# A change to a kernel

A Trainium2 kernel in raw Bass. Each change is traced through the code before it is run; then its result is given, and at the end why.

## The inputs

From the reference program:

~~~python
kernel_name = 'mk_xattn_ffn_d1_seqx_r4_563f42'
~~~

The reference program's inputs, by name, type and shape:

~~~text
x: float32 [8, 256, 256]
ctx_1024: float32 [8, 256, 256]
L0_xattn_igate_w: float32 [8, 768]
L0_xattn_igate_b: float32 [8]
L0_xattn_fgate_w: float32 [8, 768]
L0_xattn_fgate_b: float32 [8]
L0_xattn_ln_scale: float32 [256]
L0_ffn_Wr: float32 [256, 8]
L0_ffn_br: float32 [8]
L0_ffn_W1: float32 [8, 256, 1024]
L0_ffn_b1: float32 [8, 1024]
L0_ffn_W2: float32 [8, 1024, 256]
L0_ffn_b2: float32 [8, 256]
~~~

## The kernel

This version passes the check below. Parts that the changes do not touch are left out, as marked.

~~~python
from contextlib import ExitStack
import concourse.bass as bass
from concourse import mybir
ALU = mybir.AluOpType
ACT = mybir.ActivationFunctionType
AX_X = mybir.AxisListType.X
F32 = mybir.dt.float32
F32R = mybir.dt.float32r
BF16 = mybir.dt.bfloat16
U32 = mybir.dt.uint32
P = 128
MASKED = -1.0e30
DROPPED = 1.0e6
LN_EPS = 1e-5
NORM_EPS = 1e-6
class Link:
    def __init__(self, engine, sem):
        self.engine, self.sem, self.n = engine, sem, 0
    def __call__(self, instruction):
        instruction.then_inc(self.sem, 1)
        self.n += 1
        self.engine.wait_ge(self.sem, self.n)
def build_program(nc, x, ctx, igate_w, igate_b, fgate_w, fgate_b, ln_scale, Wr, br, W1, b1, W2, b2, out):
    NBATCH, S, D = x.shape
    NH = igate_w.shape[0]
    DH = D // NH
    E, _, HID = W1.shape
    N = NBATCH * S
    NT = N // P
    HALVES = S // P
    KC = D // P
    HPC = P // DH
    BH = NBATCH * NH
    CAP = N * 2 // E
    TT = CAP // P
    HJ = HID // P
    DV = DH + 1
    SCALE = float(DH) ** -0.5
    OW = P // 2
    VPAD = OW - DV + 1
    LDG = 4
    NG = NT // LDG
    ROW = D + 4
    TOKEN, FIRST, GATE = D, D + 1, D + 2
    WPIECE = 2 * HID // 4
    PIECES = 2 * KC * HID // WPIECE
    assert HALVES == 2 and KC == 2 and BH == 64 and PIECES == HJ == 8 and TT == 4
# ... lines 48 to 51 left out
    slots = nc.dram_tensor("slots", [E * CAP, ROW], F32).ap()
    parts = nc.dram_tensor("parts", [3, 2, BH, S], BF16).ap()
    both = ExitStack()
    with both:
        def sem(name):
            return both.enter_context(nc.semaphore(name))
        def sb(name, shape, dt, stack=both):
            return stack.enter_context(nc.sbuf_tensor(name, shape, dt))
        def psum(name, shape):
            return both.enter_context(nc.psum_tensor(name, shape, F32))
# ... lines 62 to 65 left out
        ps_x = psum("ps_x", [P, 1024])
        ps_t, ps_r = ps_x[:, 0:512], ps_x[:, 512:1024]
        ident = sb("ident", [P, P], F32)
# ... lines 69 to 72 left out
        first = ExitStack()
        x_all = sb("x_all", [P, NT, D], F32, first)
# ... lines 75 to 83 left out
        o_sb = sb("o_sb", [P, 2, NH * DV], F32, first)
        f_sb = sb("f_sb", [P, NH * DV], F32, first)
        h_sb = sb("h_sb", [P, 2, 2, D], F32, first)
        row = sb("row", [P, 4, 2, ROW], F32, first)
        rowT = sb("rowT", [P, KC, 2 * P], F32, first)
        pad_row = sb("pad_row", [P, ROW], F32, first)
        identb = sb("identb", [P, P], BF16, first)
        mask = sb("mask", [P, 4 * P], BF16, first)
        tri = sb("tri", [P, P], F32, first)
        stri = sb("stri", [P, P], BF16, first)
        ones = sb("ones", [P, P], F32, first)
        ones_b = sb("ones_b", [P, P], BF16, first)
# ... lines 96 to 101 left out
        br_b = sb("br_b", [P, E], F32, first)
        wr_sb = sb("wr_sb", [P, KC, E], F32, first)
# ... lines 104 to 117 left out
        mv_1 = sb("mv_1", [P, 2, 2], F32, first)
        rs_1 = sb("rs_1", [P, 2], F32, first)
        den = sb("den", [P, 2, NH], F32, first)
        iota_e = sb("iota_e", [P, E], F32, first)
        token_id = sb("token_id", [P, NT], U32, first)
        logits = sb("logits", [P, 2, E], F32, first)
        top = sb("top", [P, 2, 8], F32, first)
        topi = sb("topi", [P, 2, 8], U32, first)
        topf = sb("topf", [P, 2, 2], F32, first)
        hot = sb("hot", [P, 2, 2, E], F32, first)
        sel = sb("sel", [P, 2, E], BF16, first)
        before = sb("before", [P, NT + 1, E], BF16, first)
        gdiff = sb("gdiff", [P, 2], F32, first)
        gexp = sb("gexp", [P, 2], F32, first)
        hotrank = sb("hotrank", [P, 2, 2, E], F32, first)
        rank = sb("rank", [P, 2, 2], F32, first)
        over = sb("over", [P, 2, 2], F32, first)
        slot_f = sb("slot_f", [P, 2, 2], F32, first)
        slot_i = sb("slot_i", [P, 2, 4], U32, first)
        early = ExitStack()
# ... lines 138 to 142 left out
        am = sb("am", [BH, 2, S], F32, early)
        mrow = sb("mrow", [BH, S], F32, early)
        part = [sb(f"part{k}", [BH, 2, S], BF16, early) for k in range(3)]
        stat_x = sb("stat_x", [P, NT, 6], F32, early)
        gT = sb("gT", [2 * NH, LDG * P], F32, early)
        early.close()
        decay = sb("decay", [P, 2, NH * P], F32, first)
        cmat = sb("cmat", [P, 2, NH * P], F32, first)
# ... lines 151 to 165 left out
        dve_link, pool_link, act_link = sem("dve_link"), sem("pool_link"), sem("act_link")
# ... lines 167 to 169 left out
        consts = sem("consts")
# ... lines 171 to 183 left out
            sem("log_done"), sem("exp_done"), sem("q_ready"), sem("s_done"), sem("c_ready"), sem("o_done"))
        oT_done, oT_copied = sem("oT_done"), sem("oT_copied")
        state_done, state_ready, f_done, o_taken = sem("state_done"), sem("state_ready"), sem("f_done"), sem("o_taken")
        f_taken = sem("f_taken")
        h_stats, h_rstd, h_normed, x1_ready = sem("h_stats"), sem("h_rstd"), sem("h_normed"), sem("x1_ready")
        x1_out, x1_stats, x1_rstd, row_ready = sem("x1_out"), sem("x1_stats"), sem("x1_rstd"), sem("row_ready")
        row_turned, rowT_ready = sem("row_turned"), sem("rowT_ready")
        router_done, picked, gexp_ready, placed = sem("router_done"), sem("picked"), sem("gexp_ready"), sem("placed")
        rows_out = [sem("rows_out0"), sem("rows_out1")]
# ... lines 193 to 199 left out
        w_phase = sem("w_phase")
        acc_set, acc_in, acc_ready, res_out = sem("acc_set"), sem("acc_in"), sem("acc_ready"), sem("res_out")
        UNITS = NT
        STEPS = UNITS + 9
        NSMALL = 8
        def batch_at(step, lag):
            b = (step - lag) // 2
            return b if (step - lag) % 2 == 0 and 0 <= b < NBATCH else None
        def turn_bank(t):
            bank = (ps_s, ps_s, ps_a, ps_a)[t % 4]
            return bank[:, (t % 2) * 512:(t % 2 + 1) * 512]
        def out_bank(t):
            return (ps_a[:, 0:D], ps_a[:, 512:512 + D], ps_o[:, 0:D], ps_f[:, 0:D])[t]
        block = both.enter_context(nc.Block())
        @block.sync
        def _(sp):
            for g in range(NG):
                sp.dma_start(x_all[:, g * LDG:(g + 1) * LDG, :], x_t[:, g * LDG:(g + 1) * LDG, :]).then_inc(x_in[g], 16)
                sp.dma_start(c_all[:, g * LDG:(g + 1) * LDG, :], ctx_t[:, g * LDG:(g + 1) * LDG, :]).then_inc(c_in[g], 16)
            sp.wait_ge(pad_ready, 1)
            sp.dma_start(slots.rearrange("(t p) r -> p t r", p=P),
                         pad_row[:, :].rearrange("p (a r) -> p a r", a=1).broadcast_to([P, E * TT, ROW])).then_inc(pads_out, 16)
            def load_piece(e, j):
                if e >= 1:
                    sp.wait_ge(w_lo_ready, (e - 1) * PIECES + j + 1)
                if j < PIECES // 2:
                    k, half = j // 2, j % 2
                    src = W1[e, k * P:(k + 1) * P, half * WPIECE:(half + 1) * WPIECE]
                    sp.dma_start(w_raw[:, j, :], src).then_inc(w_in[j], 16)
                else:
                    c = 2 * (j - PIECES // 2)
                    src = W2[e, c * P:(c + 2) * P, :].rearrange("(a p) d -> p a d", p=P)
                    sp.dma_start(w_raw[:, j, :].rearrange("p (a d) -> p a d", a=2), src).then_inc(w_in[j], 16)
# ... lines 233 to 245 left out
            for b in range(NBATCH):
                sp.wait_ge(x1_ready, b + 1)
                sp.dma_start(out_t[:, 2 * b:2 * b + 2, :], x_all[:, 2 * b:2 * b + 2, :]).then_inc(x1_out, 16)
            def load_expert(e):
                if e >= 2:
                    sp.wait_ge(xg_turned, e - 1)
                    sp.wait_ge(weights_ready, e - 1)
                    sp.wait_ge(res_out, 16 * TT * (e - 1))
                sp.dma_start(xg[:, e % 2, :, :], slots[e * CAP:(e + 1) * CAP, :].rearrange("(t p) r -> p t r", p=P)
                             ).then_inc(xg_in[e % 2], 16)
                if e >= 2:
                    sp.wait_ge(acc_ready, TT * (e - 1))
                sp.dma_start(b2_b[:, e % 2, :], b2[e:e + 1, :].broadcast_to([P, D])).then_inc(b2_in[e % 2], 16)
            for s in range(2):
                sp.wait_ge(rows_out[s], 64 * NBATCH // 2)
            load_expert(0)
            load_expert(1)
# ... lines 263 to 268 left out
        def _(pool):
            link = Link(pool, pool_link)
            nc.gpsimd.memset(eps_half[:, :], -0.5)
            link(nc.gpsimd.memset(ident[:, :], 0.0))
            link(nc.gpsimd.affine_select(out=ident[:, :], in_=ident[:, :], compare_op=ALU.not_equal, fill=1.0,
                                         base=0, pattern=[[-1, P]], channel_multiplier=1))
            nc.gpsimd.memset(ones_b[:, :], 1.0)
            nc.gpsimd.memset(ones[:, :], 1.0).then_inc(consts, 1)
            def rstd_x(g):
                sl = slice(g * LDG, (g + 1) * LDG)
                pool.wait_ge(x_stats, g + 1)
                link(nc.gpsimd.tensor_scalar(rs_x[:, sl], mv_x[:, sl, 1], LN_EPS, None, ALU.add))
                nc.gpsimd.tensor_tensor(rs_x[:, sl], rs_x[:, sl], eps_half[:, 0:LDG], ALU.pow).then_inc(x_rstd, 1)
            rstd_x(0)
            nc.gpsimd.memset(tri[:, :], 1.0)
# ... lines 284 to 293 left out
                                    base=1 - P, pattern=[[0, P]], channel_multiplier=1)
            nc.gpsimd.affine_select(out=mask[:, :], in_=mask[:, :], compare_op=ALU.is_ge, fill=MASKED,
                                    base=0, pattern=[[0, 4], [1, P]], channel_multiplier=-1)
            nc.gpsimd.tensor_copy(identb[:, :], ident[:, :])
            nc.gpsimd.iota(pad_row[:, TOKEN:TOKEN + 1].bitcast(U32), pattern=[[0, 1]], base=int(DROPPED),
                           channel_multiplier=0).then_inc(pad_ready, 1)
            nc.gpsimd.iota(token_id[:, :], pattern=[[P, NT]], base=0, channel_multiplier=1)
            nc.gpsimd.iota(iota_e[:, :], pattern=[[1, E]], base=0, channel_multiplier=0,
                           allow_small_or_imprecise_dtypes=True)
            nc.gpsimd.memset(before[:, 0, :], 0.0).then_inc(consts, 1)
            rstd_x(2)
            nc.gpsimd.memset(rows_l[:, :], 1.0).then_inc(rows_set, 1)
            rstd_x(3)
            nc.gpsimd.memset(rows_r[:, :], 1.0).then_inc(rows_set, 1)
            nc.gpsimd.memset(state[:, :, :, :], 0.0)
            nc.gpsimd.memset(q_diag[:, :, :, :, :], 0.0).then_inc(consts, 1)
            link(nc.gpsimd.memset(v_aug[:, :, :], 1.0))
            for g in range(NG):
                pool.wait_ge(c_in[g], 16)
                for t in range(g * LDG, (g + 1) * LDG):
                    nc.gpsimd.tensor_copy(v_aug[:, t, 0:NH * DV].rearrange("p (h n) -> p h n", h=NH)[:, :, 0:DH], c_all[:, t, :].rearrange("p (h d) -> p h d", h=NH)
                                          ).then_inc(v_ready, 1)
            def decayed_keys(b):
                if b >= 2:
                    pool.wait_ge(state_done, b - 1)
                if b == 0:
                    pool.wait_ge(factors_ready, 1)
                nc.gpsimd.tensor_tensor(kdec[:, b % 2, :].rearrange("p (h d) -> p h d", h=NH),
                                        c_all[:, 2 * b, :].rearrange("p (h d) -> p h d", h=NH),
                                        kfac[:, b * NH:(b + 1) * NH].unsqueeze(2).broadcast_to([P, NH, DH]),
                                        ALU.mult).then_inc(kdec_ready, 1)
            decayed_keys(0)
            decayed_keys(1)
            for step in range(STEPS + 1):
                if (b := batch_at(step, -3)) is not None and b >= 2:
                    decayed_keys(b)
                if (b := batch_at(step, 2)) is not None:
                    pool.wait_ge(h_stats, b + 1)
                    link(nc.gpsimd.tensor_scalar(rs_h[:, :], mv_h[:, :, 1], LN_EPS, None, ALU.add))
                    nc.gpsimd.tensor_tensor(rs_h[:, :], rs_h[:, :], eps_half[:, 0:2], ALU.pow).then_inc(h_rstd, 1)
                if (b := batch_at(step, 3)) is not None:
                    hh = h_sb[:, b % 2, :, :]
                    pool.wait_ge(h_normed, b + 1)
                    link(nc.gpsimd.tensor_tensor(hh, hh, lns[:, :].unsqueeze(1).broadcast_to([P, 2, D]), ALU.mult))
                    x1 = x_all[:, 2 * b:2 * b + 2, :]
                    nc.gpsimd.tensor_tensor(x1, hh, x1, ALU.add).then_inc(x1_ready, 1)
                if (b := batch_at(step, 4)) is not None:
                    pool.wait_ge(x1_stats, b + 1)
                    link(nc.gpsimd.tensor_scalar(rs_1[:, :], mv_1[:, :, 1], LN_EPS, None, ALU.add))
                    nc.gpsimd.tensor_tensor(rs_1[:, :], rs_1[:, :], eps_half[:, 0:2], ALU.pow).then_inc(x1_rstd, 1)
                if (b := batch_at(step, 11)) is not None:
                    pool.wait_ge(placed, b + 1)
                    if b == 0:
                        pool.wait_ge(pads_out, 16)
                    for i in range(2):
                        for k in range(2):
                            c = 2 * i + k
                            nc.gpsimd.indirect_dma_start(
                                slots, bass.IndirectOffsetOnAxis(ap=slot_i[:, b % 2, c:c + 1], axis=0),
                                row[:, b % 4, i, :], None, bounds_check=E * CAP - 1, oob_is_err=False,
                            ).then_inc(rows_out[b % 2], 16)
            pool.wait_ge(w_phase, 1)
            nc.gpsimd.memset(acc[:, :, :], 0.0).then_inc(acc_set, 1)
            pool.wait_ge(acc_set, 1)
            pool.wait_ge(x1_out, 16 * NBATCH)
            for e in range(E):
                pool.wait_ge(xg_in[e % 2], 16 * (e // 2 + 1))
                pool.wait_ge(b2_in[e % 2], 16 * (e // 2 + 1))
                if e >= 1:
                    pool.wait_ge(res_out, 16 * TT * e)
                    pool.wait_ge(res_ready, TT * e)
                for t in range(TT):
                    nc.gpsimd.indirect_dma_start(
                        acc[:, t, :], None, out_rows,
                        bass.IndirectOffsetOnAxis(ap=xg[:, e % 2, t, TOKEN:TOKEN + 1].bitcast(U32), axis=0),
                        bounds_check=N - 1, oob_is_err=False).then_inc(acc_in, 16)
                pool.wait_ge(weights_ready, e + 1)
                for t in range(TT):
                    last = nc.gpsimd.tensor_scalar(bias_w[:, t, :], b2_b[:, e % 2, :], gate_w[:, e % 2, t:t + 1], None, ALU.mult)
                link(last)
                pool.wait_ge(acc_in, 16 * TT * (e + 1))
                for t in range(TT):
                    nc.gpsimd.tensor_tensor(acc[:, t, :], acc[:, t, :], bias_w[:, t, :], ALU.add).then_inc(acc_ready, 1)
                for t in range(TT):
                    pool.wait_ge(res_ready, TT * e + t + 1)
                    nc.gpsimd.indirect_dma_start(
                        out_rows, bass.IndirectOffsetOnAxis(ap=xg[:, e % 2, t, TOKEN:TOKEN + 1].bitcast(U32), axis=0),
                        res[:, t, :], None, bounds_check=N - 1, oob_is_err=False).then_inc(res_out, 16)
            pool.wait_ge(res_out, 16 * TT * E)
        @block.scalar
        def _(act):
            link = Link(act, act_link)
            act.dma_start(gw[0:NH, :], igate_w).then_inc(small_in, 16)
            act.dma_start(gw[NH:2 * NH, :], fgate_w).then_inc(small_in, 16)
            act.dma_start(gate_b[:, 0:NH], igate_b.rearrange("(a n) -> a n", a=1).broadcast_to([P, NH])).then_inc(small_in, 16)
            act.dma_start(gate_b[:, NH:2 * NH], fgate_b.rearrange("(a n) -> a n", a=1).broadcast_to([P, NH])).then_inc(small_in, 16)
            act.dma_start(b1_raw[:, :], b1.rearrange("e (j p) -> (e j) p", p=P)).then_inc(small_in, 16)
# ... lines 391 to 393 left out
            def gates_copy(g):
                act.wait_ge(gT_done, g + 1)
                if g >= 1:
                    act.wait_ge(gates_done, g)
                nc.scalar.activation(gT[:, :], ps_r[0:2 * NH, :], ACT.Copy).then_inc(gT_copied, 1)
# ... lines 399 to 414 left out
            def diag_queries(u):
                if u == 0:
                    act.wait_ge(consts, 3)
                if u >= 2:
                    act.wait_ge(s_done, u - 1)
                for j in range(HPC):
                    last = nc.scalar.activation(q_diag[DH * j:DH * (j + 1), u % 2, :, j, :],
                                                xcT[DH * j:DH * (j + 1), u, 0:KC, :], ACT.Copy)
                    last.then_inc(q_ready, 1)
            diag_queries(0)
            for step in range(STEPS + 1):
                if step < UNITS:
                    act.wait_ge(log_done, step + 1)
                    if step >= 2:
                        act.wait_ge(c_ready, step - 1)
                    nc.scalar.activation(decay[:, step % 2, :], ps_a[:, :], ACT.Exp).then_inc(exp_done, 1)
                if step + 1 < UNITS:
                    diag_queries(step + 1)
                if (b := batch_at(step, 7)) is not None:
                    act.wait_ge(row_turned, b + 1)
                    if b >= 1:
                        act.wait_ge(router_done, b)
                    nc.scalar.activation(rowT[:, :, :], ps_t.rearrange("p (k s) -> p k s", k=KC), ACT.Copy).then_inc(rowT_ready, 1)
                if 0 <= step - 1 < UNITS:
                    act.wait_ge(oT_done, step)
# ... lines 440 to 450 left out
                            ACT.Copy).then_inc(state_ready, 1)
                if (b := batch_at(step, 10)) is not None:
                    act.wait_ge(picked, b + 1)
                    nc.scalar.activation(gexp[:, :], gdiff[:, :], ACT.Exp).then_inc(gexp_ready, 1)
                if 0 <= (j := step - 4) < PIECES:
                    act.wait_ge(w_in[j], 16)
                    nc.scalar.activation(w_hi[0][:, j, :], w_raw[:, j, :], ACT.Copy).then_inc(w_hi_ready, 1)
            def x_high(e):
                act.wait_ge(xg_turned, e + 1)
                if e >= 2:
                    act.wait_ge(ffn1_done, HJ * (e - 1))
                nc.scalar.activation(x_hi[:, e % 2, :, :], ps_x[:, :].rearrange("p (k s) -> p k s", k=KC), ACT.Copy
                                     ).then_inc(x_hi_ready, 1)
# ... lines 464 to 483 left out
        def _(dve):
            link = Link(dve, dve_link)
            for g in range(NG):
# ... lines 487 to 495 left out
                for t in tiles:
                    if t >= LDG:
                        dve.wait_ge(xc_turned, t - LDG + 1)
                    nc.vector.tensor_scalar(xn[:, t % LDG, :], x_all[:, t, :], mv_x[:, t, 0:1], rs_x[:, t:t + 1],
                                            ALU.subtract, ALU.mult).then_inc(xn_ready, 1)
                if g == 0:
                    dve.wait_ge(gw_turned, 1)
                    w = 2 * NH
                    nc.vector.tensor_copy(gw_q[:, :, :], ps_t[:, 0:2 * w].rearrange("p (k n) -> p k n", k=KC))
                    nc.vector.tensor_copy(b1_cols[:, :], ps_t[:, 6 * w:6 * w + E * HJ])
                    link(nc.vector.tensor_copy(gw_v[:, :, :], ps_t[:, 4 * w:6 * w].rearrange("p (k n) -> p k n", k=KC)))
                    nc.vector.tensor_tensor(gw_c[:, :, :], ps_t[:, 2 * w:4 * w].rearrange("p (k n) -> p k n", k=KC),
                                            gw_v[:, :, :], ALU.add).then_inc(gw_ready, 1)
            dve.wait_ge(gates_done, NG)
            dve.wait_ge(small_in, 16 * NSMALL)
            link(nc.vector.tensor_tensor(gates[:, :, :], ps_f[:, 0:NT * 2 * NH].rearrange("p (t n) -> p t n", t=NT),
                                         gate_b[:, :].unsqueeze(1).broadcast_to([P, NT, 2 * NH]), ALU.add))
            nc.vector.scalar_tensor_tensor(out=fabs[:, :, :], in0=gates[:, :, NH:2 * NH], scalar=-1.0,
                                           in1=gates[:, :, NH:2 * NH], op0=ALU.mult, op1=ALU.max).then_inc(fabs_ready, 1)
            dve.wait_ge(softplus_ready, 1)
            nc.vector.scalar_tensor_tensor(out=logf[:, :, :], in0=gates[:, :, NH:2 * NH], scalar=0.0, in1=fabs[:, :, :],
                                           op0=ALU.min, op1=ALU.subtract).then_inc(logf_ready, 1)
            dve.wait_ge(csum_done, 1)
            for i in range(2):
# ... lines 520 to 527 left out
            dve.wait_ge(a_copied, 1)
            nc.vector.tensor_tensor_scan(mrow[:, :], am[:, 0, :], am[:, 0, :], -3.0e38, ALU.max, ALU.max).then_inc(m_scanned, 1)
            dve.wait_ge(m_scanned, 1)
            link(nc.vector.tensor_scalar(am[:, 1, :], mrow[:, :], -1.0, None, ALU.mult))
            for k in range(3):
                nc.vector.tensor_copy(part[k][:, :, :], am[:, :, :]).then_inc(parts_ready, 1)
                dve.wait_ge(parts_ready, k + 1)
                if k < 2:
# ... lines 536 to 543 left out
            for step in range(STEPS + 1):
# ... lines 545 to 607 left out
                    last.then_inc(x1_stats, 1)
                if (b := batch_at(step, 5)) is not None:
                    dve.wait_ge(x1_rstd, b + 1)
                    if b >= 4:
                        dve.wait_ge(rows_out[b % 2], 64 * (b // 2 - 1))
                    for i in range(2):
                        last = nc.vector.tensor_scalar(row[:, b % 4, i, 0:D], x_all[:, 2 * b + i, :], mv_1[:, i, 0:1],
                                                       rs_1[:, i:i + 1], ALU.subtract, ALU.mult)
                    last.then_inc(row_ready, 1)
                if (b := batch_at(step, 11)) is not None:
                    dve.wait_ge(router_done, min(b + 2, NBATCH + 1))
                    link(nc.vector.tensor_tensor(hotrank[:, :, :, :], hot[:, :, :, :],
                                                 ps_r[:, 64:64 + 2 * E].rearrange("p (i e) -> p i e", i=2).unsqueeze(2)
                                                 .broadcast_to([P, 2, 2, E]), ALU.mult))
                    link(nc.vector.tensor_reduce(rank[:, :, :], hotrank[:, :, :, :], AX_X, ALU.add))
                    nc.vector.tensor_scalar(over[:, :, :], rank[:, :, :], float(CAP), DROPPED, ALU.is_ge, ALU.mult)
                    link(nc.vector.scalar_tensor_tensor(out=slot_f[:, :, :], in0=topf[:, :, :], scalar=float(CAP),
                                                        in1=rank[:, :, :], op0=ALU.mult, op1=ALU.add))
                    if b >= 2:
                        dve.wait_ge(rows_out[b % 2], 64 * (b // 2))
                    nc.vector.tensor_tensor(slot_i[:, b % 2, :].rearrange("p (i k) -> p i k", i=2), slot_f[:, :, :],
                                            over[:, :, :], ALU.add)
                    dve.wait_ge(gexp_ready, b + 1)
                    rw = row[:, b % 4, :, :]
                    link(nc.vector.tensor_scalar(gdiff[:, :], gexp[:, :], 1.0, None, ALU.add))
                    link(nc.vector.reciprocal(rw[:, :, GATE], gdiff[:, :]))
                    nc.vector.tensor_tensor(rw[:, :, GATE + 1], gexp[:, :], rw[:, :, GATE], ALU.mult)
                    nc.vector.tensor_copy(rw[:, :, FIRST], topf[:, :, 0])
                    nc.vector.tensor_copy(rw[:, :, TOKEN].bitcast(U32), token_id[:, 2 * b:2 * b + 2]).then_inc(placed, 1)
                if (b := batch_at(step, 9)) is not None:
                    dve.wait_ge(router_done, b + 1)
                    if b >= 1:
                        dve.wait_ge(gexp_ready, b)
                        dve.wait_ge(placed, b)
                    link(nc.vector.tensor_tensor(logits[:, :, :], ps_r[:, 0:2 * E].rearrange("p (i e) -> p i e", i=2),
                                                 br_b[:, :].unsqueeze(1).broadcast_to([P, 2, E]), ALU.add))
                    for i in range(2):
                        last = nc.vector.max(top[:, i, :], logits[:, i, :])
                    link(last)
                    for i in range(2):
                        last = nc.vector.max_index(topi[:, i, :], top[:, i, :], logits[:, i, :])
                    nc.vector.tensor_tensor(gdiff[:, :], top[:, :, 1], top[:, :, 0], ALU.subtract)
                    link(last)
                    link(nc.vector.tensor_copy(topf[:, :, :], topi[:, :, 0:2]))
                    link(nc.vector.tensor_tensor(hot[:, :, :, :],
                                                 iota_e[:, :].unsqueeze(1).unsqueeze(1).broadcast_to([P, 2, 2, E]),
                                                 topf[:, :, :].unsqueeze(3).broadcast_to([P, 2, 2, E]), ALU.is_equal))
                    link(nc.vector.tensor_tensor(sel[:, :, :], hot[:, :, 0, :], hot[:, :, 1, :], ALU.add))
                    link(nc.vector.tensor_tensor(before[:, 2 * b + 1, :], before[:, 2 * b, :], sel[:, 0, :], ALU.add))
                    nc.vector.tensor_tensor(before[:, 2 * b + 2, :], before[:, 2 * b + 1, :], sel[:, 1, :], ALU.add
                                            ).then_inc(picked, 1)
                if 0 <= (j := step - 5) < PIECES:
                    dve.wait_ge(w_hi_ready, j + 1)
                    nc.vector.tensor_tensor(w_lo[0][:, j, :], w_raw[:, j, :], w_hi[0][:, j, :].bitcast(F32), ALU.subtract
                                            ).then_inc(w_lo_ready, 1)
            dve.wait_ge(placed, NBATCH)
            nc.vector.memset(gate_w[:, :, :], 0.0).then_inc(w_phase, 1)
            dve.wait_ge(w_phase, 1)
            def x_low(e):
                dve.wait_ge(x_hi_ready, e + 1)
                nc.vector.tensor_tensor(x_lo[:, e % 2, :, :], ps_x[:, :].rearrange("p (k s) -> p k s", k=KC),
                                        x_hi[:, e % 2, :, :].bitcast(F32), ALU.subtract).then_inc(x_lo_ready, 1)
            def slot_weights(e):
                s = e % 2
                dve.wait_ge(xg_in[s], 16 * (e // 2 + 1))
                nc.vector.scalar_tensor_tensor(out=gate_w[:, s, :], in0=xg[:, s, :, FIRST], scalar=float(e),
                                               in1=xg[:, s, :, GATE], op0=ALU.is_equal, op1=ALU.mult)
                link(nc.vector.scalar_tensor_tensor(out=gate_2[:, s, :], in0=xg[:, s, :, FIRST], scalar=float(e),
                                                    in1=xg[:, s, :, GATE + 1], op0=ALU.not_equal, op1=ALU.mult))
                nc.vector.tensor_tensor(gate_w[:, s, :], gate_w[:, s, :], gate_2[:, s, :], ALU.add).then_inc(weights_ready, 1)
            def results(e):
                for t in range(TT):
                    if t == 0:
                        dve.wait_ge(ffn2_done, HJ * (e + 1))
                        if e >= 1:
                            dve.wait_ge(res_out, 16 * TT * e)
                    dve.wait_ge(acc_ready, TT * e + t + 1)
                    nc.vector.scalar_tensor_tensor(out=res[:, t, :], in0=out_bank(t), scalar=gate_w[:, e % 2, t:t + 1],
                                                   in1=acc[:, t, :], op0=ALU.mult, op1=ALU.add).then_inc(res_ready, 1)
            x_low(0)
            slot_weights(0)
            for g in range(E * HJ):
# ... lines 690 to 692 left out
                if e + 1 < E:
                    dve.wait_ge(w_hi_ready, PIECES * (e + 1) + j + 1)
                    nc.vector.tensor_tensor(w_lo[(e + 1) % 2][:, j, :], w_raw[:, j, :], w_hi[(e + 1) % 2][:, j, :].bitcast(F32),
                                            ALU.subtract).then_inc(w_lo_ready, 1)
# ... lines 697 to 706 left out
        def _(pe):
            mm = nc.tensor.matmul
            pe.wait_ge(consts, 1)
            w = 2 * NH
            def turn_weights():
                pe.wait_ge(small_in, 16 * NSMALL)
                for c in range(6):
                    nc.tensor.transpose(ps_t[:, c * w:(c + 1) * w], gw[:, c * P:(c + 1) * P], ident[0:w, 0:w])
                nc.tensor.transpose(ps_t[:, 6 * w:6 * w + E * HJ], b1_raw[:, :], ident[0:E * HJ, 0:E * HJ]
                                    ).then_inc(gw_turned, 1)
            def turn(t):
                pe.wait_ge(xn_ready, t + 1)
                pe.wait_ge(c_in[t // LDG], 16)
                if t >= 4:
                    pe.wait_ge(xc_copied, t - 3)
                bank = turn_bank(t)
                for k in range(KC):
                    nc.tensor.transpose(bank[:, (KC + k) * P:(KC + k + 1) * P], c_all[:, t, k * P:(k + 1) * P], ident[:, :])
                for k in range(KC):
                    last = nc.tensor.transpose(bank[:, k * P:(k + 1) * P], xn[:, t % LDG, k * P:(k + 1) * P], ident[:, :])
                last.then_inc(xc_turned, 1)
            def gate_product(g):
                pe.wait_ge(xc_copied, (g + 1) * LDG)
                if g >= 1:
                    pe.wait_ge(gT_copied, g)
                for c in range(2 * KC):
                    lhs = gw_q[:, c, :] if c < KC else gw_c[:, c - KC, :]
                    last = mm(ps_r[0:w, :], lhs, xcT[:, g * LDG:(g + 1) * LDG, c, :], start=(c == 0), stop=(c == 2 * KC - 1))
                last.then_inc(gT_done, 1)
            def gate_turn(g):
                pe.wait_ge(gT_copied, g + 1)
                for t in range(LDG):
                    last = nc.tensor.transpose(ps_f[:, (g * LDG + t) * w:(g * LDG + t + 1) * w], gT[:, t * P:(t + 1) * P],
                                               ident[0:w, 0:w])
                last.then_inc(gates_done, 1)
            for t in range(NT):
                turn(t)
                if t == 1:
                    turn_weights()
                if t == 2 * LDG - 1:
                    pe.wait_ge(gw_ready, 1)
# ... lines 748 to 754 left out
            pe.wait_ge(logf_ready, 1)
            pe.wait_ge(consts, 2)
            mm(ps_t[:, 0:NT * NH], tri[:, :], logf[:, :, :].rearrange("p t h -> p (t h)"), start=True, stop=False,
               skip_group_check=True)
            mm(ps_t[:, 0:NT * NH].rearrange("p (b i h) -> p b i h", i=2, h=NH)[:, :, 1, :], ones[:, :],
               logf[:, :, :].rearrange("p (b i) h -> p b i h", i=2)[:, :, 0, :], start=False, stop=True,
               skip_group_check=True).then_inc(csum_done, 1)
            pe.wait_ge(acol_ready, 1)
            for i in range(2):
# ... lines 764 to 770 left out
            pe.wait_ge(mtok_ready, 1)
            mm(ps_o[:, 0:BH], last_row[:, :], mtok[:, 0, :], start=True, stop=True).then_inc(ref_ready, 1)
            def log_decay(u):
                b, i = divmod(u, 2)
# ... lines 775 to 787 left out
            def scores(u):
                pe.wait_ge(q_ready, HPC * (u + 1))
                if u >= 1:
                    pe.wait_ge(c_ready, u)
                for k in range(KC):
                    last = mm(ps_s[:, k * 512:(k + 1) * 512], xcT[:, u, KC + k, :],
                              q_diag[:, u % 2, k, :, :].rearrange("p j s -> p (j s)"), start=True, stop=True)
                last.then_inc(s_done, 1)
            def attend(u):
                pe.wait_ge(c_ready, u + 1)
                pe.wait_ge(v_ready, u + 1)
                if u >= 1:
                    pe.wait_ge(oT_copied, u)
                for h in range(NH):
                    at, col = OW * (h % 2), (h // 2) * P
                    last = mm(ps_o[at:at + OW, col:col + P], v_aug[:, u, h * DV:h * DV + OW], cmat[:, u % 2, h * P:(h + 1) * P],
                              start=True, stop=True, skip_group_check=True)
                last.then_inc(oT_done, 1)
            def turn_back(u):
                pe.wait_ge(oT_copied, u + 1)
                if u >= 1:
                    pe.wait_ge(o_taken, u)
                turned = (u + 1 - 7) // 2 + 1
                if turned >= 1:
                    pe.wait_ge(rowT_ready, turned)
                for m in range(NH // 2):
                    last = nc.tensor.transpose(ps_t[:, m * P:(m + 1) * P], oT_sb[:, m * P:(m + 1) * P], ident[:, :])
                last.then_inc(o_done, 1)
            for step in range(STEPS + 1):
                if step < UNITS:
                    log_decay(step)
                if (b := batch_at(step, 7)) is not None:
                    pe.wait_ge(row_ready, b + 1)
                    if b >= 1:
                        pe.wait_ge(rowT_ready, b)
                    pe.wait_ge(o_taken, min(step - 1, UNITS))
                    for k in range(KC):
                        for i in range(2):
                            last = nc.tensor.transpose(ps_t[:, (2 * k + i) * P:(2 * k + i + 1) * P],
                                                       row[:, b % 4, i, k * P:(k + 1) * P], ident[:, :])
                    last.then_inc(row_turned, 1)
                ranked, routed = batch_at(step, 11), batch_at(step, 9)
                if ranked is not None:
                    b = ranked
                    pe.wait_ge(picked, b + 1)
                    if b >= 1:
                        pe.wait_ge(placed, b)
                    for i in range(2):
                        mm(ps_r[:, 64 + i * E:64 + (i + 1) * E], stri[:, :], sel[:, i, :], start=True, stop=False)
                        last = mm(ps_r[:, 64 + i * E:64 + (i + 1) * E], ones_b[:, :], before[:, 2 * b + i, :], start=False, stop=True)
                if routed is not None:
                    b = routed
                    pe.wait_ge(rowT_ready, b + 1)
                    if b >= 1:
                        pe.wait_ge(picked, b)
                    for i in range(2):
                        for k in range(KC):
                            last = mm(ps_r[:, i * E:(i + 1) * E], rowT[:, k, i * P:(i + 1) * P], wr_sb[:, k, :],
                                      start=(k == 0), stop=(k == KC - 1))
                if ranked is not None or routed is not None:
                    last.then_inc(router_done, 1)
                if 0 <= step - 1 < UNITS:
                    attend(step - 1)
# ... lines 851 to 854 left out
                if (b := batch_at(step, 0)) is not None:
                    pe.wait_ge(kdec_ready, b + 1)
                    pe.wait_ge(v_ready, 2 * b + 2)
                    if b >= 1:
                        pe.wait_ge(f_taken, b)
                    for k in range(KC):
                        n = HPC * DV
# ... lines 862 to 870 left out
            def turn_slots(e):
                pe.wait_ge(xg_in[e % 2], 16 * (e // 2 + 1))
                if e >= 1:
                    pe.wait_ge(x_lo_ready, e)
                else:
                    pe.wait_ge(placed, NBATCH)
                for k in range(KC):
                    for t in range(TT):
                        last = nc.tensor.transpose(ps_x[:, k * CAP + t * P:k * CAP + (t + 1) * P],
                                                   xg[:, e % 2, t, k * P:(k + 1) * P], ident[:, :])
                last.then_inc(xg_turned, 1)
# ... lines 882 to 912 left out
            LAG = 2
# ... lines 914 to 920 left out
_INS = ["x", "ctx_1024", "L0_xattn_igate_w", "L0_xattn_igate_b", "L0_xattn_fgate_w", "L0_xattn_fgate_b",
        "L0_xattn_ln_scale", "L0_ffn_Wr", "L0_ffn_br", "L0_ffn_W1", "L0_ffn_b1", "L0_ffn_W2", "L0_ffn_b2"]
_OUTS = [((8, 256, 256), "float32")]
def kernel(**inputs):
# ... lines 925 to 930 left out
    for name in _INS:
        a = _np.ascontiguousarray(inputs[name])
        arrays[f"in_{name}_dram"] = a
        args.append(nc.dram_tensor(f"in_{name}_dram", a.shape, _mybir.dt.from_np(a.dtype), kind="ExternalInput").ap())
    for i, (shape, dtype) in enumerate(_OUTS):
        dt = _mybir.dt.from_np(_np.dtype(dtype))
        args.append(nc.dram_tensor(f"out_{i}_dram", shape, dt, kind="ExternalOutput").ap())
# ... lines 938 to 942 left out
~~~

## The check

Each version is built for the chip and then run in the instruction-level simulator with its race detector on. The run must end, and the outputs must be finite and agree with the reference within bounds. A version can fail by a data race, a semaphore race, a deadlock, NaN or inf, wrong values, a read of memory that it has not written, or a refusal by the build. The simulator fills memory that was never written with NaN and refuses most reads of bytes that still belong to an earlier tile. The race detector takes semaphore waits and drains, with what follows from them, as order. Queue order serves between TensorE's matmuls and transposes, except in the row-tile case below; on another engine it does not order a compute instruction's write after an earlier compute instruction's read, whatever the distance. It also counts as data races, when nothing orders them, two engines on one PSUM bank and 32-partition quadrant, reads included; two matmuls from different row tiles of one tiling mode into one bank and quadrant; and two Pool instructions in which different Q7 cores both read or both write the same 16 partitions, the cores being counted from each operand's start partition. A wait on an engine's compute instruction covers its earlier compute instructions. Most reads of SBUF or PSUM bytes last written under another tensor's name are refused, padding included.

## Change 1, to the kernel above

~~~diff
--- before.py
+++ after.py
@@ -41,6 +41,7 @@
     LDG = 4
     NG = NT // LDG
     ROW = D + 4
+    ROWS = 5
     TOKEN, FIRST, GATE = D, D + 1, D + 2
     WPIECE = 2 * HID // 4
     PIECES = 2 * KC * HID // WPIECE
@@ -84,7 +85,7 @@
         o_sb = sb("o_sb", [P, 2, NH * DV], F32, first)
         f_sb = sb("f_sb", [P, NH * DV], F32, first)
         h_sb = sb("h_sb", [P, 2, 2, D], F32, first)
-        row = sb("row", [P, 4, 2, ROW], F32, first)
+        row = sb("row", [P, ROWS, 2, ROW], F32, first)
         rowT = sb("rowT", [P, KC, 2 * P], F32, first)
         pad_row = sb("pad_row", [P, ROW], F32, first)
         identb = sb("identb", [P, P], BF16, first)
@@ -123,12 +124,12 @@
         logits = sb("logits", [P, 2, E], F32, first)
         top = sb("top", [P, 2, 8], F32, first)
         topi = sb("topi", [P, 2, 8], U32, first)
-        topf = sb("topf", [P, 2, 2], F32, first)
-        hot = sb("hot", [P, 2, 2, E], F32, first)
+        topf = sb("topf", [P, 2, 2, 2], F32, first)
+        hot = sb("hot", [P, 2, 2, 2, E], F32, first)
         sel = sb("sel", [P, 2, E], BF16, first)
         before = sb("before", [P, NT + 1, E], BF16, first)
-        gdiff = sb("gdiff", [P, 2], F32, first)
-        gexp = sb("gexp", [P, 2], F32, first)
+        gdiff = sb("gdiff", [P, 2, 2], F32, first)
+        gexp = sb("gexp", [P, 2, 2], F32, first)
         hotrank = sb("hotrank", [P, 2, 2, E], F32, first)
         rank = sb("rank", [P, 2, 2], F32, first)
         over = sb("over", [P, 2, 2], F32, first)
@@ -144,7 +145,7 @@
         mrow = sb("mrow", [BH, S], F32, early)
         part = [sb(f"part{k}", [BH, 2, S], BF16, early) for k in range(3)]
         stat_x = sb("stat_x", [P, NT, 6], F32, early)
-        gT = sb("gT", [2 * NH, LDG * P], F32, early)
+        gT = am[0:2 * NH, :, :].rearrange("p q s -> p (q s)")
         early.close()
         decay = sb("decay", [P, 2, NH * P], F32, first)
         cmat = sb("cmat", [P, 2, NH * P], F32, first)
@@ -200,11 +201,15 @@
         w_phase = sem("w_phase")
         acc_set, acc_in, acc_ready, res_out = sem("acc_set"), sem("acc_in"), sem("acc_ready"), sem("res_out")
         UNITS = NT
-        STEPS = UNITS + 9
+        STEPS = UNITS + 10
         NSMALL = 8
         def batch_at(step, lag):
             b = (step - lag) // 2
             return b if (step - lag) % 2 == 0 and 0 <= b < NBATCH else None
+        def logits_at(b):
+            return (b % 2) * 2 * E
+        def rank_at(b):
+            return (2 + b % 2) * 2 * E
         def turn_bank(t):
             bank = (ps_s, ps_s, ps_a, ps_a)[t % 4]
             return bank[:, (t % 2) * 512:(t % 2 + 1) * 512]
@@ -270,10 +275,10 @@
             link = Link(pool, pool_link)
             nc.gpsimd.memset(eps_half[:, :], -0.5)
             link(nc.gpsimd.memset(ident[:, :], 0.0))
-            link(nc.gpsimd.affine_select(out=ident[:, :], in_=ident[:, :], compare_op=ALU.not_equal, fill=1.0,
-                                         base=0, pattern=[[-1, P]], channel_multiplier=1))
+            nc.gpsimd.affine_select(out=ident[:, :], in_=ident[:, :], compare_op=ALU.not_equal, fill=1.0,
+                                         base=0, pattern=[[-1, P]], channel_multiplier=1).then_inc(consts, 1)
             nc.gpsimd.memset(ones_b[:, :], 1.0)
-            nc.gpsimd.memset(ones[:, :], 1.0).then_inc(consts, 1)
+            nc.gpsimd.memset(ones[:, :], 1.0)
             def rstd_x(g):
                 sl = slice(g * LDG, (g + 1) * LDG)
                 pool.wait_ge(x_stats, g + 1)
@@ -294,6 +299,7 @@
                                     base=1 - P, pattern=[[0, P]], channel_multiplier=1)
             nc.gpsimd.affine_select(out=mask[:, :], in_=mask[:, :], compare_op=ALU.is_ge, fill=MASKED,
                                     base=0, pattern=[[0, 4], [1, P]], channel_multiplier=-1)
+            pool.wait_ge(consts, 1)
             nc.gpsimd.tensor_copy(identb[:, :], ident[:, :])
             nc.gpsimd.iota(pad_row[:, TOKEN:TOKEN + 1].bitcast(U32), pattern=[[0, 1]], base=int(DROPPED),
                            channel_multiplier=0).then_inc(pad_ready, 1)
@@ -341,7 +347,7 @@
                     pool.wait_ge(x1_stats, b + 1)
                     link(nc.gpsimd.tensor_scalar(rs_1[:, :], mv_1[:, :, 1], LN_EPS, None, ALU.add))
                     nc.gpsimd.tensor_tensor(rs_1[:, :], rs_1[:, :], eps_half[:, 0:2], ALU.pow).then_inc(x1_rstd, 1)
-                if (b := batch_at(step, 11)) is not None:
+                if (b := batch_at(step, 12)) is not None:
                     pool.wait_ge(placed, b + 1)
                     if b == 0:
                         pool.wait_ge(pads_out, 16)
@@ -350,7 +356,7 @@
                             c = 2 * i + k
                             nc.gpsimd.indirect_dma_start(
                                 slots, bass.IndirectOffsetOnAxis(ap=slot_i[:, b % 2, c:c + 1], axis=0),
-                                row[:, b % 4, i, :], None, bounds_check=E * CAP - 1, oob_is_err=False,
+                                row[:, b % ROWS, i, :], None, bounds_check=E * CAP - 1, oob_is_err=False,
                             ).then_inc(rows_out[b % 2], 16)
             pool.wait_ge(w_phase, 1)
             nc.gpsimd.memset(acc[:, :, :], 0.0).then_inc(acc_set, 1)
@@ -451,8 +457,8 @@
                             ACT.Copy).then_inc(state_ready, 1)
                 if (b := batch_at(step, 10)) is not None:
                     act.wait_ge(picked, b + 1)
-                    nc.scalar.activation(gexp[:, :], gdiff[:, :], ACT.Exp).then_inc(gexp_ready, 1)
-                if 0 <= (j := step - 4) < PIECES:
+                    nc.scalar.activation(gexp[:, b % 2, :], gdiff[:, b % 2, :], ACT.Exp).then_inc(gexp_ready, 1)
+                if 0 <= (j := step - 1) < PIECES:
                     act.wait_ge(w_in[j], 16)
                     nc.scalar.activation(w_hi[0][:, j, :], w_raw[:, j, :], ACT.Copy).then_inc(w_hi_ready, 1)
             def x_high(e):
@@ -498,7 +504,7 @@
                         dve.wait_ge(xc_turned, t - LDG + 1)
                     nc.vector.tensor_scalar(xn[:, t % LDG, :], x_all[:, t, :], mv_x[:, t, 0:1], rs_x[:, t:t + 1],
                                             ALU.subtract, ALU.mult).then_inc(xn_ready, 1)
-                if g == 0:
+                if g == 1:
                     dve.wait_ge(gw_turned, 1)
                     w = 2 * NH
                     nc.vector.tensor_copy(gw_q[:, :, :], ps_t[:, 0:2 * w].rearrange("p (k n) -> p k n", k=KC))
@@ -608,55 +614,55 @@
                     last.then_inc(x1_stats, 1)
                 if (b := batch_at(step, 5)) is not None:
                     dve.wait_ge(x1_rstd, b + 1)
-                    if b >= 4:
-                        dve.wait_ge(rows_out[b % 2], 64 * (b // 2 - 1))
-                    for i in range(2):
-                        last = nc.vector.tensor_scalar(row[:, b % 4, i, 0:D], x_all[:, 2 * b + i, :], mv_1[:, i, 0:1],
+                    if b >= ROWS:
+                        dve.wait_ge(rows_out[(b - ROWS) % 2], 64 * ((b - ROWS) // 2 + 1))
+                    for i in range(2):
+                        last = nc.vector.tensor_scalar(row[:, b % ROWS, i, 0:D], x_all[:, 2 * b + i, :], mv_1[:, i, 0:1],
                                                        rs_1[:, i:i + 1], ALU.subtract, ALU.mult)
                     last.then_inc(row_ready, 1)
+                if (b := batch_at(step, 9)) is not None:
+                    dve.wait_ge(router_done, b + 1)
+                    if b >= 2:
+                        dve.wait_ge(gexp_ready, b - 1)
+                        dve.wait_ge(placed, b - 1)
+                    link(nc.vector.tensor_tensor(logits[:, :, :], ps_r[:, logits_at(b):logits_at(b) + 2 * E].rearrange("p (i e) -> p i e", i=2),
+                                                 br_b[:, :].unsqueeze(1).broadcast_to([P, 2, E]), ALU.add))
+                    for i in range(2):
+                        last = nc.vector.max(top[:, i, :], logits[:, i, :])
+                    link(last)
+                    for i in range(2):
+                        last = nc.vector.max_index(topi[:, i, :], top[:, i, :], logits[:, i, :])
+                    nc.vector.tensor_tensor(gdiff[:, b % 2, :], top[:, :, 1], top[:, :, 0], ALU.subtract)
+                    link(last)
+                    link(nc.vector.tensor_copy(topf[:, b % 2, :, :], topi[:, :, 0:2]))
+                    link(nc.vector.tensor_tensor(hot[:, b % 2, :, :, :],
+                                                 iota_e[:, :].unsqueeze(1).unsqueeze(1).broadcast_to([P, 2, 2, E]),
+                                                 topf[:, b % 2, :, :].unsqueeze(3).broadcast_to([P, 2, 2, E]), ALU.is_equal))
+                    link(nc.vector.tensor_tensor(sel[:, :, :], hot[:, b % 2, :, 0, :], hot[:, b % 2, :, 1, :], ALU.add))
+                    link(nc.vector.tensor_tensor(before[:, 2 * b + 1, :], before[:, 2 * b, :], sel[:, 0, :], ALU.add))
+                    nc.vector.tensor_tensor(before[:, 2 * b + 2, :], before[:, 2 * b + 1, :], sel[:, 1, :], ALU.add
+                                            ).then_inc(picked, 1)
                 if (b := batch_at(step, 11)) is not None:
                     dve.wait_ge(router_done, min(b + 2, NBATCH + 1))
-                    link(nc.vector.tensor_tensor(hotrank[:, :, :, :], hot[:, :, :, :],
-                                                 ps_r[:, 64:64 + 2 * E].rearrange("p (i e) -> p i e", i=2).unsqueeze(2)
+                    link(nc.vector.tensor_tensor(hotrank[:, :, :, :], hot[:, b % 2, :, :, :],
+                                                 ps_r[:, rank_at(b):rank_at(b) + 2 * E].rearrange("p (i e) -> p i e", i=2).unsqueeze(2)
                                                  .broadcast_to([P, 2, 2, E]), ALU.mult))
                     link(nc.vector.tensor_reduce(rank[:, :, :], hotrank[:, :, :, :], AX_X, ALU.add))
                     nc.vector.tensor_scalar(over[:, :, :], rank[:, :, :], float(CAP), DROPPED, ALU.is_ge, ALU.mult)
-                    link(nc.vector.scalar_tensor_tensor(out=slot_f[:, :, :], in0=topf[:, :, :], scalar=float(CAP),
+                    link(nc.vector.scalar_tensor_tensor(out=slot_f[:, :, :], in0=topf[:, b % 2, :, :], scalar=float(CAP),
                                                         in1=rank[:, :, :], op0=ALU.mult, op1=ALU.add))
                     if b >= 2:
                         dve.wait_ge(rows_out[b % 2], 64 * (b // 2))
                     nc.vector.tensor_tensor(slot_i[:, b % 2, :].rearrange("p (i k) -> p i k", i=2), slot_f[:, :, :],
                                             over[:, :, :], ALU.add)
                     dve.wait_ge(gexp_ready, b + 1)
-                    rw = row[:, b % 4, :, :]
-                    link(nc.vector.tensor_scalar(gdiff[:, :], gexp[:, :], 1.0, None, ALU.add))
-                    link(nc.vector.reciprocal(rw[:, :, GATE], gdiff[:, :]))
-                    nc.vector.tensor_tensor(rw[:, :, GATE + 1], gexp[:, :], rw[:, :, GATE], ALU.mult)
-                    nc.vector.tensor_copy(rw[:, :, FIRST], topf[:, :, 0])
+                    rw = row[:, b % ROWS, :, :]
+                    link(nc.vector.tensor_scalar(gdiff[:, b % 2, :], gexp[:, b % 2, :], 1.0, None, ALU.add))
+                    link(nc.vector.reciprocal(rw[:, :, GATE], gdiff[:, b % 2, :]))
+                    nc.vector.tensor_tensor(rw[:, :, GATE + 1], gexp[:, b % 2, :], rw[:, :, GATE], ALU.mult)
+                    nc.vector.tensor_copy(rw[:, :, FIRST], topf[:, b % 2, :, 0])
                     nc.vector.tensor_copy(rw[:, :, TOKEN].bitcast(U32), token_id[:, 2 * b:2 * b + 2]).then_inc(placed, 1)
-                if (b := batch_at(step, 9)) is not None:
-                    dve.wait_ge(router_done, b + 1)
-                    if b >= 1:
-                        dve.wait_ge(gexp_ready, b)
-                        dve.wait_ge(placed, b)
-                    link(nc.vector.tensor_tensor(logits[:, :, :], ps_r[:, 0:2 * E].rearrange("p (i e) -> p i e", i=2),
-                                                 br_b[:, :].unsqueeze(1).broadcast_to([P, 2, E]), ALU.add))
-                    for i in range(2):
-                        last = nc.vector.max(top[:, i, :], logits[:, i, :])
-                    link(last)
-                    for i in range(2):
-                        last = nc.vector.max_index(topi[:, i, :], top[:, i, :], logits[:, i, :])
-                    nc.vector.tensor_tensor(gdiff[:, :], top[:, :, 1], top[:, :, 0], ALU.subtract)
-                    link(last)
-                    link(nc.vector.tensor_copy(topf[:, :, :], topi[:, :, 0:2]))
-                    link(nc.vector.tensor_tensor(hot[:, :, :, :],
-                                                 iota_e[:, :].unsqueeze(1).unsqueeze(1).broadcast_to([P, 2, 2, E]),
-                                                 topf[:, :, :].unsqueeze(3).broadcast_to([P, 2, 2, E]), ALU.is_equal))
-                    link(nc.vector.tensor_tensor(sel[:, :, :], hot[:, :, 0, :], hot[:, :, 1, :], ALU.add))
-                    link(nc.vector.tensor_tensor(before[:, 2 * b + 1, :], before[:, 2 * b, :], sel[:, 0, :], ALU.add))
-                    nc.vector.tensor_tensor(before[:, 2 * b + 2, :], before[:, 2 * b + 1, :], sel[:, 1, :], ALU.add
-                                            ).then_inc(picked, 1)
-                if 0 <= (j := step - 5) < PIECES:
+                if 0 <= (j := step - 2) < PIECES:
                     dve.wait_ge(w_hi_ready, j + 1)
                     nc.vector.tensor_tensor(w_lo[0][:, j, :], w_raw[:, j, :], w_hi[0][:, j, :].bitcast(F32), ALU.subtract
                                             ).then_inc(w_lo_ready, 1)
@@ -741,7 +747,7 @@
                 last.then_inc(gates_done, 1)
             for t in range(NT):
                 turn(t)
-                if t == 1:
+                if t == 3:
                     turn_weights()
                 if t == 2 * LDG - 1:
                     pe.wait_ge(gw_ready, 1)
@@ -824,25 +830,25 @@
                     for k in range(KC):
                         for i in range(2):
                             last = nc.tensor.transpose(ps_t[:, (2 * k + i) * P:(2 * k + i + 1) * P],
-                                                       row[:, b % 4, i, k * P:(k + 1) * P], ident[:, :])
+                                                       row[:, b % ROWS, i, k * P:(k + 1) * P], ident[:, :])
                     last.then_inc(row_turned, 1)
                 ranked, routed = batch_at(step, 11), batch_at(step, 9)
                 if ranked is not None:
                     b = ranked
                     pe.wait_ge(picked, b + 1)
-                    if b >= 1:
-                        pe.wait_ge(placed, b)
-                    for i in range(2):
-                        mm(ps_r[:, 64 + i * E:64 + (i + 1) * E], stri[:, :], sel[:, i, :], start=True, stop=False)
-                        last = mm(ps_r[:, 64 + i * E:64 + (i + 1) * E], ones_b[:, :], before[:, 2 * b + i, :], start=False, stop=True)
+                    if b >= 2:
+                        pe.wait_ge(placed, b - 1)
+                    for i in range(2):
+                        mm(ps_r[:, rank_at(b) + i * E:rank_at(b) + (i + 1) * E], stri[:, :], sel[:, i, :], start=True, stop=False)
+                        last = mm(ps_r[:, rank_at(b) + i * E:rank_at(b) + (i + 1) * E], ones_b[:, :], before[:, 2 * b + i, :], start=False, stop=True)
                 if routed is not None:
                     b = routed
                     pe.wait_ge(rowT_ready, b + 1)
-                    if b >= 1:
-                        pe.wait_ge(picked, b)
+                    if b >= 2:
+                        pe.wait_ge(picked, b - 1)
                     for i in range(2):
                         for k in range(KC):
-                            last = mm(ps_r[:, i * E:(i + 1) * E], rowT[:, k, i * P:(i + 1) * P], wr_sb[:, k, :],
+                            last = mm(ps_r[:, logits_at(b) + i * E:logits_at(b) + (i + 1) * E], rowT[:, k, i * P:(i + 1) * P], wr_sb[:, k, :],
                                       start=(k == 0), stop=(k == KC - 1))
                 if ranked is not None or routed is not None:
                     last.then_inc(router_done, 1)
~~~

### Trace

1. Hunks in order.
   - `ROWS = 5` is new, and `row` grows from 4 to 5 slots.
   - `topf`, `hot`, `gdiff` and `gexp` get a leading index of 2.
   - `gT` becomes a view of `am`.
   - `STEPS` goes from UNITS+9 to UNITS+10.
   - `logits_at` and `rank_at` give columns of `ps_r` by parity.
   - The `consts` increment moves from the `ones` memset to the `ident` affine_select, and a Pool wait is added before `identb`.
   - The Pool scatter moves from lag 11 to lag 12.
   - ACT writes `gexp[:, b % 2]`; `w_hi` pieces move to step-1 and `w_lo` pieces to step-2.
   - The DVE reads of the turned gate weights move to g == 1, and PE's `turn_weights` to t == 3.
   - DVE now runs the lag 9 block before the lag 11 block, with looser waits.
   - PE waits `placed` b-1 and `picked` b-1 instead of b.

2. Constants. N = 2048 and CAP = 512, so E = 8; NH = 8, UNITS = 16, and steps run 0..26. `logits_at` is 0 or 16 and `rank_at` is 32 or 48, each 16 columns wide, ending at 64 of 512. All four pieces lie in the one bank of `ps_r`. Bytes are disjoint between parities; the bank is not.

3. `consts`. Value 1 now means `ident` is written, which is what the transposes need. `ones` and `ones_b` precede `memset(before...)`, whose increment makes 2, and csum waits `consts, 2`. `identb` copies after Pool's own wait for 1. The first `link` still orders the memset of `ident` before the select. The printed uses hold.

4. `gT` in `am`. Shape [64,2,256] cut to 16 partitions gives [16,512], matching `ps_r[0:2 * NH, :]`. ACT writes it and PE reads it up to `gates_done` = NG. The later fill of `am` is partly left out, but DVE waits `gates_done, NG` before gates, logf and csum, so work after `csum_done` is behind those reads. The tensor name is also one and the same.

5. Weights turn. PE at t = 3 does `turn_weights`; DVE at g = 1, after its printed `xn` loop, waits `gw_turned, 1`. Tiles 4..7 need `xc_turned` 1..4, which PE gives in turns 0..3. PE waits `gw_ready` only after turn(7), whose `xn_ready` 8 came earlier on DVE. No cycle in the printed lines.

6. Row ring. For b = 5, DVE at step 15 waits `rows_out[0]` >= 64, which is batch 0, scattered at Pool step 12. Could batch 2 feed that count? It needs `placed` 3, made later in DVE's step 15, so only batch 0 can. For b = 6 the wait is `rows_out[1]` >= 64, batch 1, with batch 3 not placed until step 17. For b = 7 it is `rows_out[0]` >= 128, batch 2. The last scatter, batch 7, is at step 26, which `range(STEPS + 1)` reaches.

7. Small double buffers. The lag 9 block of b writes `topf`, `hot` and `gdiff` at b % 2, after `placed` b-1, which ends lag 11 of b-2, and `gexp_ready` b-1, which ends ACT's read. `sel` is single: PE's rank matmuls of b-1 and router matmuls of b share one step, and `router_done` b+1 rides on the last of them, so waiting for it frees `sel`. `gexp[b % 2]` is rewritten after `picked` b+1, behind lag 11 of b-2. These hold.

8. Weight split moved earlier. ACT at step 1 waits `w_in[0]`, and DVE at step 2 waits `w_hi_ready` 1. The SP issue of those loads is left out; the printed waits carry the data order. Space: `row` adds 2080 bytes per partition, the small tiles add about 160, and `gT` takes away 2048 in its stack. Growth is small and the total cannot be formed.

9. Bank of `ps_r`. Which DVE reads must precede a PE write there? At step s = 2b+9, DVE runs first
   `logits ... ps_r[:, logits_at(b)...]`, ending in `picked` b+1, then lag 11 of b-1 with
   `hotrank ... ps_r[:, rank_at(b)...]`, ending in `placed` b.
   PE's next write is at step s+2, ranked batch b: it waits `picked, b + 1` and `placed, b - 1`. The first covers the logits read but not the hotrank read, which comes after it on DVE. The second ends lag 11 of b-2 only. In the old order lag 11 ran before lag 9, so `picked` covered both.

10. Can another PE wait cover it? First trip: PE step 13, ranked 1, against DVE step 11, hotrank of batch 0. PE's lag 7 wait `o_taken, min(step - 1, UNITS)` is 12, which may fall in DVE's step 12; the taking lines are left out, so this trip stays open.

11. A late trip: PE step 19, ranked batch 4.
    - Lag 7 batch 6: `row_ready` 7, made in DVE step 17 before its lag 9 block; `o_taken` is min(18,16) = 16, about the last unit, already required at PE step 17.
    - `rowT_ready` comes from ACT after `row_turned`, so it descends from an earlier row write and earlier router work.
    - `picked` 5 is from DVE step 17, lag 9 of batch 4; `placed` is 3, from DVE step 15.
    - `attend`, `log_decay` and the state products ended before step 18.
    
    DVE step 17, lag 11 of batch 3, reads `ps_r[:, 48:64]` after `picked` 5. PE then writes `ps_r[:, 32:48]`. Nothing orders them: TensorE write and VectorE read, one bank, all four quadrants. PE step 23 repeats it without even a row wait: ranked 6 waits `picked` 7 and `placed` 5, while DVE step 21 reads the rank of batch 5.

12. Does parity save it? No. The PSUM section of the Trainium skill says a matmul write and a VectorE read in the same bank and quadrant collide whether or not their columns are disjoint, and that guarding goes by bank and quadrant. The router matmul of step 19 is in the same position: its `picked, b - 1` is weaker still.

13. Weighing. Row ring, small buffers, consts and the weights turn close on their printed waits. The bank pair of step 11 does not: it follows from printed lines alone once `o_taken` saturates. The values would likely be right, since the bytes are disjoint, so the forecast is a report of a data race on the `ps_r` bank between PE's rank or router matmuls and DVE's hotrank read.

Verdict before the run: it fails with a data race (chance of passing: 6 in 100).

### Result

The version failed with a data race.

~~~text
PsumBankConflict: PSUM bank conflict (core 0): PE WRITE(ps_x) and the earlier DVE READ(ps_x) both use PSUM bank 7, partitions 0-31, and nothing orders them: the earlier instruction is DVE instruction #342 and engine PE is only synchronized with DVE instructions through #341.
Prior Instruction I-2422 : DVE TensorTensor wait:S[router_done]>=5 out=[dt.float32@hotrank_set:[[32, 128], [1, 32]]] in=[dt.float32@hot_set+32:[[64, 128], [1, 32]], dt.float32@ps_x_set+560:[[1024, 128], [8, 2], [0, 2], [1, 8]]] op=AluOpType.mult  update:S[dve_link]++1
Current Instruction I-3881 :  PE Matmult wait:S[placed]>=3 out=[dt.float32@ps_x_set+544:[[1024, 128], [1, 8]]] in=[dt.bfloat16@sel_set:[[16, 128], [1, 8]], dt.bfloat16@stri_set:[[128, 128], [1, 128]]] start_tensor_calc=True stop_tensor_calc=False tile_size=(128, 128) tile_position=(0, 0) 
~~~

## Trying a fix

Step 11 found this: `ps_x_set+560` is `rank_at(3)`, read by DVE #342 after `router_done` 5; `+544` is `rank_at(4)`, written after `placed` 3, synchronized through #341. PE needs `placed` b at every rank write from b = 1; the router matmuls behind it inherit that.

~~~diff
--- before.py
+++ after.py
@@ -837,6 +837,6 @@
                     b = ranked
                     pe.wait_ge(picked, b + 1)
-                    if b >= 2:
-                        pe.wait_ge(placed, b - 1)
+                    if b >= 1:
+                        pe.wait_ge(placed, b)
                     for i in range(2):
                         mm(ps_r[:, rank_at(b) + i * E:rank_at(b) + (i + 1) * E], stri[:, :], sel[:, i, :], start=True, stop=False)
~~~

`placed` b ends DVE's lag 11 block of batch b-1, so its `hotrank` read precedes the rank write, and `picked` b+1 covers the logits read. No cycle: that block needs `router_done` b+1, given one PE trip earlier. Router batch b+1 follows in PE's queue. The remaining risk is the later phase, not reached at PE's failing write: the shifted layout and left-out overlays may hide a second fault. Chance of passing: 84 in 100.

The patched version passed the check.

The run confirms that `placed` b supplies the missing order; no run was on a chip. The patch cures the fault by restoring the earlier wait. "PE needs `placed` b" says too much: of that block only the `hotrank` read of b-1 has to come first. Given up is the rank matmuls' overlap with the rest of that lag 11 block, and the column parity of `ps_r` opens no overlap, since all its columns share one bank. The other hunks passed only together.

## Why change 1 failed

The deciding rule is the PSUM page's in the Trainium skill: order by bank and quadrant, not by address; the check applies the same rule. Before the change the lines were protected twice, by lag 11 running ahead of `picked` and by `placed, b`. By that page, if the two accesses overlapped in time, a chip would end the run with an error status and the read could return wrong data. That is not run.

The trace in hindsight. Steps 9, 11 and 12 decided it and hold; step 11 named the very pair. Step 10 left the first trip open on the hidden `o_taken` lines. The first report is at batch 4, so earlier trips likely were ordered there.

Step 11's claim about `o_taken` needs none of those lines: PE step 17 waits for 16 before its router matmuls, and `hotrank` of batch 3 waits `router_done` 5, which those matmuls give, so that count came before the read.

Step 8 left the unseen load issue and the total of the space open; the patched version keeps that part unchanged and passes. The router matmul that step 12 names stands behind the rank matmuls in PE's queue, so the same `placed` wait covers it.

To carry over. When blocks on an engine that uses PSUM are reordered, or a PSUM tile is split by columns, check that the waits before each matmul cover every earlier access by another engine to the bank and 32-partition quadrants that it writes, not only those to its own columns.
